# A change to a kernel

A Trainium2 kernel in raw Bass. Each change is traced through the code before it is run; then its result is given, and at the end why.

## The inputs

From the reference program:

~~~python
kernel_name = 'mk_flamingo_gated_d1_seqx_r8_055a3b'
~~~

The reference program's inputs, by name, type and shape:

~~~text
x: float32 [4, 256, 256]
ctx_2048: float32 [4, 256, 256]
g_xattn: float32 [1]
g_ffn: float32 [1]
L0_xattn_ln_w: float32 [256]
L0_xattn_ln_b: float32 [256]
L0_xattn_wq: float32 [2048, 256]
L0_xattn_wq_scale: float32 []
L0_xattn_q_in_scale: float32 [256]
L0_xattn_wqx: float32 [2048, 256]
L0_xattn_wqx_scale: float32 []
L0_xattn_qx_in_scale: float32 [256]
L0_xattn_wk: float32 [1024, 256]
L0_xattn_wk_scale: float32 []
L0_xattn_k_in_scale: float32 [256]
L0_xattn_wv: float32 [1024, 256]
L0_xattn_wv_scale: float32 []
L0_xattn_v_in_scale: float32 [256]
L0_xattn_w_kv_x: float32 [2048, 256]
L0_xattn_qln_w: float32 [128]
L0_xattn_qln_b: float32 [128]
L0_xattn_kln_w: float32 [128]
L0_xattn_kln_b: float32 [128]
L0_xattn_qxln_w: float32 [128]
L0_xattn_qxln_b: float32 [128]
L0_xattn_kxln_w: float32 [128]
L0_xattn_kxln_b: float32 [128]
L0_xattn_wproj: float32 [256, 4096]
L0_xattn_proj_w_scale: float32 []
L0_xattn_proj_in_scale: float32 []
L0_xattn_proj_smooth: float32 [4096]
L0_ffn_w_gate: float32 [256, 8]
L0_ffn_w1: float32 [8, 256, 512]
L0_ffn_w3: float32 [8, 256, 512]
L0_ffn_w2: float32 [8, 512, 256]
~~~

## The kernel

This version passes the check below. Parts that the changes do not touch are left out, as marked.

~~~python
from contextlib import ExitStack
import concourse.bass as bass
from concourse import mybir
P = 128
F32, F32R = mybir.dt.float32, mybir.dt.float32r
BF16, F16, I16 = mybir.dt.bfloat16, mybir.dt.float16, mybir.dt.int16
ALU = mybir.AluOpType
ACT = mybir.ActivationFunctionType
AX = mybir.AxisListType.X
EPS = 1e-5
FP8_MAX = 448.0
GRID = 2.0 ** -8
# ... lines 13 to 18 left out
def attention(nc, x, ctxT, wT, wkvT, wpT, cols, eye, acc, attn_gate, ident, col, half, spare, row_norm):
    B, S, H = x.shape
    T = B * S
    NT = T // P
    KT = H // P
    ST = S // P
    D = P
    G = 8
    BLK = 8 * D
    NC_C = 6
    HC = 2 * S
    es = ExitStack()
    with es:
        def sb(name, shape, dt=F32):
            return es.enter_context(nc.sbuf_tensor(name, shape, dt))
        def sem(name):
            return es.enter_context(nc.semaphore(name))
        def bank(name):
            return es.enter_context(nc.psum_tensor(name, [P, 512], F32))
        inv_in = sb("inv_in", [P, 8])
        inv_smooth = sb("inv_smooth", [P, 32])
        head_w = sb("head_w", [P, 8])
# ... lines 41 to 46 stand in the diff
        start = sb("start", [P, QN + NC_C * D // 2])
        xq = sb("xq", [P, 4, KT, T], F32R)
        ctx_hi = sb("ctx_hi", [P, KT, T], F32R)
        ctx_lo = sb("ctx_lo", [P, KT, T], F32R)
        w_raw = spare[:].rearrange("p (k c) -> p k c", k=KT)
# ... lines 52 to 56 left out
        w_scale = sb("w_scale", [P, KT, 8])
        w_mean = sb("w_mean", [P, KT, NC_C])
# ... lines 59 to 78 left out
        y_bf = sb("y_bf", [P, 2, 2 * S], BF16)
        y16 = sb("y16", [P, 2, 2 * S], F16)
        cq = sb("cq", [P, 2, 2, 2 * S], F32R)
        gate = sb("gate", [P, 4])
        pj_a, pj_b = bank("pj_a"), bank("pj_b")
        s_bank = [bank("s_0"), bank("s_1")]
        t_bank = [bank("t_0"), bank("t_1")]
        o_bank, acc_bank = bank("o_bank"), bank("acc_bank")
        cols_loaded = sem("cols_loaded")
        x_loaded = [sem(f"x_loaded_{c}") for c in range(3)]
        ctx_loaded = [sem(f"ctx_loaded_{c}") for c in range(3)]
        w_loaded, wp_loaded = sem("w_loaded"), sem("wp_loaded")
# ... lines 91 to 97 stand in the diff
        wp_hi_done, wp_ready = sem("wp_hi_done"), sem("wp_ready")
        pj_done, stats_ready, var_eps, rstd_ready, normq_done, normkv_done = (
            sem("pj_done"), sem("stats_ready"), sem("var_eps"), sem("rstd_ready"),
            sem("normq_done"), sem("normkv_done"))
        tq_done, aff_done, qhi_done, khi_done, ksplit_done, qsplit_done, xsplit_done = (
            sem("tq_done"), sem("aff_done"), sem("qhi_done"), sem("khi_done"), sem("ksplit_done"),
            sem("qsplit_done"), sem("xsplit_done"))
        scores_done, max_done, exp_done, rsum_ready, probs_ready = (
            sem("scores_done"), sem("max_done"), sem("exp_done"), sem("rsum_ready"), sem("probs_ready"))
        pt_done, pthi_done, ptlo_done = sem("pt_done"), sem("pthi_done"), sem("ptlo_done")
        pv_done, o_read, clip_done, grid_done, cq_done = (
            sem("pv_done"), sem("o_read"), sem("clip_done"), sem("grid_done"), sem("cq_done"))
        out_done, acc_read = sem("out_done"), sem("acc_read")
        gated, x_reloaded, x1_ready = sem("gated"), sem("x_reloaded"), sem("x1_ready")
        x1_stats, x1_mean, x1_eps, x1_rstd_ready = sem("x1_stats"), sem("x1_mean"), sem("x1_eps"), sem("x1_rstd_ready")
        act_gate, w_meaned, w_scales_ready = sem("act_gate"), sem("w_meaned"), sem("w_scales_ready")
        ones_set, inverted = sem("ones_set"), sem("inverted")
        pool_gate, sync_gate, var_eps0 = sem("pool_gate"), sem("sync_gate"), sem("var_eps0")
        W_DMAS = 6
        U = B * G
# ... lines 118 to 135 stand in the diff
            return not isinstance(unit, int) or unit < U
        def later(g, par, b, by):
# ... lines 138 to 147 stand in the diff
            wkv_v = wkvT.rearrange("(k p) c -> p k c", p=P)
            wp_v = wpT.rearrange("(n p) o -> p n o", p=P)
            def load_w(g):
                for blk, src, at, n in ((0, wq_v, g * 2 * D, 2), (2, wq_v, g * 2 * D + 2 * G * D, 2),
                                        (4, wq_v, g * D + 4 * G * D, 1), (7, wq_v, g * D + 5 * G * D, 1),
                                        (5, wkv_v, g * D, 1), (6, wkv_v, g * D + G * D, 1)):
                    sp.dma_start(w_raw[:, :, blk * D:(blk + n) * D],
                                 src[:, :, bass.ds(at, n * D)]).then_inc(w_loaded, 16)
            def load_wp(g):
                for a in range(2):
                    sp.dma_start(wp_raw[:, 2 * a:2 * a + 2, :],
                                 wp_v[:, bass.ds(g * 2 + a * 2 * G, 2), :]).then_inc(wp_loaded, 16)
            def load_x(c):
                t = slice(*chunks[c])
                sp.dma_start(acc[:, t], x.rearrange("b (s p) h -> p (b s) h", p=P)[:, t]).then_inc(x_loaded[c], 16)
# ... lines 163 to 182 left out
            sp.wait_ge(w_ready, G)
            sp.dma_start(x1, x.rearrange("b (s p) h -> p (b s) h", p=P)).then_inc(x_reloaded, 16)
        @block.tensor
        def _(pe):
            def project_q(v, par, b, st, to=pj_a, free=None):
                n = 2 * v + st if free is None else free
                t0 = (b * ST + st) * P
                if above(n, 0):
                    pe.wait_ge(normq_done, n)
# ... lines 192 to 196 left out
            def project_kv(v, par, b, st, to=pj_b, free=None):
                n = 2 * v + st if free is None else free
                t0 = (b * ST + st) * P
                if above(n, 0):
                    pe.wait_ge(normkv_done, n)
# ... lines 202 to 210 left out
            def scores(u, b, a, st):
# ... lines 212 to 226 left out
            def turn_probs(u, a, st):
# ... lines 228 to 236 left out
            def turn_heads(u, b, i, to=hd_bank):
                if i < 2:
                    pe.wait_ge((normq_done, normkv_done)[i], 2 * u + 2)
                if u > 0:
                    pe.wait_ge(aff_done, 3 * u + i)
# ... lines 242 to 246 left out
            def values(u, b, a):
# ... lines 248 to 274 left out
            def turn_input(c):
                pe.wait_ge(z_ready, c + 1)
                if c == 2:
                    pe.wait_ge(xq_y, 16)
                for k in range(KT):
                    for j, t in enumerate(range(*chunks[c])):
                        to = t_bank[c][:, (k * 2 + j) * P:(k * 2 + j + 1) * P] if c < 2 else t_bank[k][:, j * P:(j + 1) * P]
                        m = pe.transpose(to, acc[:, t, k * P:(k + 1) * P], ident[:])
                m.then_inc(zt_done, 1)
            pe.wait_ge(cols_loaded, 32)
            turn_input(0)
            turn_input(1)
            pe.wait_ge(xq_ready, 8)
            pe.wait_ge(w_ready, 1)
            for n in range(2):
                project_q(0, 0, 0, n, early_banks[n][0], 0)
# ... lines 291 to 307 stand in the diff
                bh = later(g, par, b, 1)[2]
                g1, p1, b1 = later(g, par, b, -1)
                g2, p2, b2 = later(g, par, b, -2)
                if above(u, 0):
                    turn_probs(u - 1, 1, 0)
                scores(u, b, 0, 0)
# ... lines 314 to 322 stand in the diff
                    project_q(u + 2, pv, bv, 0)
                if above(u, 0):
                    turn_probs(u - 1, 1, 1)
                if below(u + 2):
                    project_kv(u + 2, pv, bv, 0)
# ... lines 328 to 337 left out
                if below(u + 2):
                    project_q(u + 2, pv, bv, 1)
                    project_kv(u + 2, pv, bv, 1)
                values(u, b, 0)
                if above(u, 0):
# ... lines 343 to 349 stand in the diff
            values(U - 1, B - 1, 1)
            for st in range(ST):
                out_project(G - 1, 1, B - 1, U - 1, st)
        @block.scalar
        def _(act):
            def square_q(v, st, src=pj_a):
                act.wait_ge(pj_done, 2 * (2 * v + st) + 1)
                for j in range(4):
                    act.activation(sq_junk[:, j, :], src[:, j * D:(j + 1) * D], ACT.Square, scale=float(D) ** -0.5,
                                   accum_out=ssq[:, st, j:j + 1])
            def square_kv(v, b, st, src=pj_b):
                act.wait_ge(pj_done, 2 * (2 * v + st) + 2)
                for j in range(2):
                    act.activation(sq_junk[:, 4 + j, :], src[:, j * D:(j + 1) * D], ACT.Square, scale=float(D) ** -0.5,
                                   accum_out=ssq[:, st, 4 + j:5 + j])
                if st == 0 and above(v, B - 1):
                    act.wait_ge(pv_done, 2 * v - 2 * B + 2)
                act.copy(v_hi[:, b, st, :], src[:, 2 * D:4 * D]).then_inc(stats_ready, 1)
            def exps(u, a, st):
                f = 4 * u + 2 * a + st
                act.wait_ge(max_done, f + 1)
                if above(f, 1):
                    act.wait_ge(pt_done, f - 1)
                for h in range(2):
                    e = act.activation(probs[:, st, h * S:(h + 1) * S], s_bank[st][:, h * S:(h + 1) * S], ACT.Exp,
                                       bias=nmax[:, st, h:h + 1], accum_out=psumm[:, st, h:h + 1])
                e.then_inc(exp_done, 1)
            def probs_hi(u, a, st):
                act.wait_ge(pt_done, 4 * u + 2 * a + st + 1)
                act.copy(pt_hi[:, :, st * P:(st + 1) * P],
                         pt_bank[:].rearrange("p (n s) -> p n s", n=4)).then_inc(pthi_done, 1)
            def affine(u, i, src=hd_bank):
                act.wait_ge(tq_done, 3 * u + i + 1)
                at = (0, 2 * HC, HC)[i]
                for w, c0, n in (((0, 0, HC),), ((2, 0, S), (3, S, S)), ((1, 0, HC),))[i]:
                    m = act.activation(qk[:, at + c0:at + c0 + n], src[:, c0:c0 + n], ACT.Identity,
                                       scale=head_w[:, 2 * w:2 * w + 1], bias=head_w[:, 2 * w + 1:2 * w + 2])
                m.then_inc(aff_done, 1)
            def smooth(g, u, a):
# ... lines 389 to 393 left out
                    act.wait_ge(clip_done, n - 1)
                    if not isinstance(n, int):
                        act.sem_inc(act_gate, 1)
                for h in range(2):
                    m = act.activation(y_bf[:, a, h * S:(h + 1) * S], o_bank[:, h * S:(h + 1) * S], ACT.Copy,
# ... lines 399 to 408 stand in the diff
                act.copy(w_ring[:, par, 0, k, c0:c0 + BLK // 2], w_raw[:, k, c0:c0 + BLK // 2]).then_inc(w_hi_done, 1)
            act.wait_ge(cols_loaded, 32)
            act.activation(gate[:, 0:1], col[:, C_SCAL + S_GX:C_SCAL + S_GX + 1], ACT.Tanh).then_inc(gated, 1)
# ... lines 412 to 419 stand in the diff
                act.wait_ge(ctx_loaded[c], 16)
                t = slice(chunks[c][0] * P, chunks[c][1] * P)
                act.copy(ctx_hi[:, :, t], ctx_raw[:, :, t]).then_inc(ctx_hi_done, 1)
            def square(n):
                v, st = n // ST, n % ST
                if n >= 1:
                    act.wait_ge(stats_ready, n)
                if n >= 2:
                    act.wait_ge(rstd_ready, n - 1)
                square_q(v, st, early_banks[n][0])
                square_kv(v, v, st, early_banks[n][1])
# ... lines 431 to 460 stand in the diff
                    for n in ((c,) if g > 0 else (c, c + 1)):
                        if 0 <= n < 4:
                            weights_hi(g + 1, (g + 1) % 2, n)
            def step(g, par, b):
# ... lines 465 to 483 stand in the diff
                probs_hi(u, 0, 0)
                if below(u + 1):
                    affine(u + 1, 1)
                probs_hi(u, 0, 1)
                exps(u, 1, 0)
                if below(u + 2):
                    square_q(u + 2, 1)
# ... lines 491 to 497 stand in the diff
        @block.vector
        def _(dve):
            def head_bc(r, n):
                return r.rearrange("p (n o) -> p n o", o=1).broadcast_to([P, n, D])
            def normalise_q(v, b, st, src=pj_a):
                dve.wait_ge(rstd_ready, 2 * v + st + 1)
                dve.tensor_tensor(qn[:, b % 2, st, 0:4 * D].rearrange("p (n d) -> p n d", d=D),
                                  src[:].rearrange("p (n d) -> p n d", d=D), head_bc(rstd[:, st, 0:4], 4),
                                  ALU.mult).then_inc(normq_done, 1)
            def normalise_kv(v, b, st, src=pj_b):
                dve.wait_ge(rstd_ready, 2 * v + st + 1)
                dve.tensor_tensor(qn[:, b % 2, st, 4 * D:6 * D].rearrange("p (n d) -> p n d", d=D),
                                  src[:, 0:2 * D].rearrange("p (n d) -> p n d", d=D),
                                  head_bc(rstd[:, st, 4:6], 2), ALU.mult)
                dve.tensor_tensor(v_lo[:, b, st, :], src[:, 2 * D:4 * D], v_hi[:, b, st, :].bitcast(F32),
                                  ALU.subtract).then_inc(normkv_done, 1)
            def split_heads(u, b, i):
                c = slice(*((0, HC), (2 * HC, 3 * HC), (HC, 2 * HC))[i])
                if i == 1:
                    dve.wait_ge(aff_done, 3 * u + 2)
# ... lines 518 to 523 left out
            def row_max(u, a, st):
                dve.wait_ge(scores_done, 4 * u + 2 * a + st + 1)
                dve.tensor_reduce(nmax[:, st, :], s_bank[st][:].rearrange("p (h t) -> p h t", h=2), AX, ALU.max,
                                  negate=True).then_inc(max_done, 1)
            def row_sum(u, a, st):
                dve.wait_ge(exp_done, 4 * u + 2 * a + st + 1)
                dve.reciprocal(rsum[:, st, :], psumm[:, st, :]).then_inc(rsum_ready, 1)
            def probs_lo(u, a, st):
                dve.wait_ge(pthi_done, 4 * u + 2 * a + st + 1)
                c = slice(st * P, (st + 1) * P)
                dve.tensor_tensor(pt_lo[:, :, c], pt_bank[:].rearrange("p (n s) -> p n s", n=4),
                                  pt_hi[:, :, c].bitcast(F32), ALU.subtract).then_inc(ptlo_done, 1)
            def quantise(u, a):
# ... lines 537 to 540 left out
                dve.tensor_scalar(y16[:, a, :], y_bf[:, a, :], -CLIP, CLIP, ALU.max, ALU.min).then_inc(clip_done, 1)
                dve.wait_ge(clip_done, n + 1)
                dve.tensor_scalar(y16[:, a, :].bitcast(I16), y16[:, a, :].bitcast(I16), ROUND7, -ROUND7,
                                  ALU.add, ALU.add).then_inc(grid_done, 1)
            def accumulate(u, b):
                dve.wait_ge(out_done, u + 1)
                a = acc[:, b * ST:(b + 1) * ST, :].rearrange("p s h -> p (s h)")
                if u < B:
                    dve.tensor_copy(a, acc_bank[:]).then_inc(acc_read, 1)
                else:
                    dve.tensor_tensor(a, acc_bank[:], a, ALU.add).then_inc(acc_read, 1)
            def x1_tiles(b):
# ... lines 553 to 555 left out
                dve.wait_ge(acc_read, U - B + b + 1)
                for t in tiles:
                    dve.scalar_tensor_tensor(x1[:, t, :], acc[:, t, :], attn_gate[:, 0:1], x1[:, t, :],
                                             ALU.mult, ALU.add).then_inc(x1_ready, 1)
# ... lines 560 to 565 left out
            def x1_normalise(b):
                dve.wait_ge(x1_rstd_ready, b + 1)
                for t in range(b * ST, (b + 1) * ST):
                    dve.tensor_scalar(acc[:, t, :], x1[:, t, :], x1_mv[:, t, 0:1], x1_rstd[:, t:t + 1],
                                      ALU.subtract, ALU.mult).then_inc(row_norm, 1)
            def sum_weights(g, k):
                dve.wait_ge(w_loaded, 16 * W_DMAS * (g + 1))
                dve.tensor_reduce(w_sum[:, k], w_raw[:, k, 0:NC_C * D].rearrange("p (n d) -> p n d", d=D), AX,
                                  ALU.add).then_inc(w_summed, 1)
                dve.wait_ge(w_summed, KT * g + (1 - k if g == 0 else k) + 1)
                dve.tensor_scalar(w_mean[:, k], w_sum[:, k], -1.0 / D, None, ALU.mult).then_inc(w_meaned, 1)
            def centre_weights(g, k, blocks):
                dve.wait_ge(w_meaned, KT * g + (1 - k if g == 0 else k) + 1)
                for n in blocks:
                    w = w_raw[:, k, n * D:(n + 1) * D]
                    if n < NC_C:
                        m = dve.tensor_scalar(w, w, w_mean[:, k, n:n + 1], w_scale[:, k, n:n + 1], ALU.add, ALU.mult)
                    else:
                        m = dve.tensor_scalar(w, w, w_scale[:, k, n:n + 1], None, ALU.mult)
# ... lines 585 to 595 stand in the diff
                dve.wait_ge(x_loaded[c], 16)
                for t in tiles:
                    dve.bn_stats(stat6[:, t, :], acc[:, t, :]).then_inc(ln_chain, 1)
                dve.wait_ge(ln_chain, tiles[-1] + 1)
                for t in tiles:
                    m = dve.bn_aggr(mv[:, t, :], stat6[:, t, :])
                m.then_inc(ln_stats, 1)
            def row_normalise(c):
                dve.wait_ge(ln_rstd, c + 1)
                for t in range(*chunks[c]):
                    m = dve.tensor_scalar(acc[:, t, :], acc[:, t, :], mv[:, t, 0:1], lnr[:, t:t + 1], ALU.subtract, ALU.mult)
                m.then_inc(z_ready, 1)
# ... lines 608 to 615 stand in the diff
                dve.wait_ge(xq_clip, n + 1)
                dve.tensor_scalar(to, to, ROUND7, -ROUND7, ALU.add, ALU.add).then_inc(xq_grid, 1)
            def quantise_in(first, last):
                for n in range(first, last):
                    clip_in(n)
                    if n > first:
                        round_in(n - 1)
                round_in(last - 1)
            def ctx_rest(c):
                dve.wait_ge(ctx_hi_done, c + 1)
                t = slice(chunks[c][0] * P, chunks[c][1] * P)
                dve.tensor_tensor(ctx_lo[:, :, t], ctx_raw[:, :, t], ctx_hi[:, :, t].bitcast(F32),
                                  ALU.subtract).then_inc(ctx_split, 1)
            dve.memset(half[:], -0.5).then_inc(ones_set, 1)
            dve.memset(w_scale[:], 1.0).then_inc(ones_set, 1)
# ... lines 631 to 638 left out
            dve.tensor_scalar(inv_smooth[:], inv_smooth[:], GRID, None, ALU.mult)
            for i in range(4):
                v = inv_in[:, i * KT:(i + 1) * KT]
                dve.scalar_tensor_tensor(in_scale[:, i * KT:(i + 1) * KT], v, GRID, col[:, C_LNW:C_LNW + KT], ALU.mult, ALU.mult)
                m = dve.scalar_tensor_tensor(in_shift[:, i * KT:(i + 1) * KT], v, GRID, col[:, C_LNB:C_LNB + KT],
# ... lines 644 to 697 stand in the diff
                    centre_weights(g + 2, 0, ((0, 1, 2, 3), (4, 5, 7))[place])
                if b == 0 and g > 0 and g + 1 < G:
                    centre_weights(g + 1, 1, ((0, 1, 2, 3), (4, 5, 7))[place])
# ... lines 701 to 725 stand in the diff
                    for c in ((0, 1) if g == 0 else (2,)):
# ... lines 727 to 733 stand in the diff
                probs_lo(u, 0, 0)
                if below(u + 2):
                    normalise_kv(u + 2, bv, 0)
                row_max(u, 1, 0)
                row_max(u, 1, 1)
# ... lines 739 to 750 left out
                if g + 1 < G and g > 0 and b == 0:
                    for c in (0, 1):
                        weights_lo(g + 1, 1 - par, c)
                if g + 1 < G and b == 1:
# ... lines 755 to 761 stand in the diff
            probs_lo(U - 1, 1, 1)
            x1_tiles(B - 2)
            quantise(U - 1, 1)
            x1_normalise(B - 3)
# ... lines 766 to 770 left out
        def _(pool):
# ... lines 772 to 775 left out
            def power(v, st):
                n = 2 * v + st
                wait(stats_ready, n + 1)
                pool.tensor_scalar(rstd[:, st, 0:6], ssq[:, st, 0:6], EPS, 1.0, ALU.add, ALU.mult).then_inc(var_eps, 1)
                wait(var_eps, n + 1)
                pool.tensor_tensor(rstd[:, st, 0:6], rstd[:, st, 0:6], half[:, 0:6], ALU.pow).then_inc(rstd_ready, 1)
            def scale_probs(u, a, st):
                wait(rsum_ready, 4 * u + 2 * a + st + 1)
                for h in range(2):
                    c = slice(h * S, (h + 1) * S)
                    m = pool.tensor_scalar(probs[:, st, c], probs[:, st, c], rsum[:, st, h:h + 1], 1.0,
                                           ALU.mult, ALU.mult)
                m.then_inc(probs_ready, 1)
            def heads_hi(u, b, i):
                wait(aff_done, 3 * u + i + 1)
                c = slice(i // 2 * HC, (i // 2 + 1) * HC)
                pool.tensor_scalar(qk_hi[:, b % 2, c], qk[:, c], 1.0, 1.0, ALU.mult, ALU.mult).then_inc(qhi_done, 1)
# ... lines 793 to 798 left out
            def x1_power(b):
                pool.wait_ge(x1_mean, (b + 1) * ST)
                r = x1_rstd[:, b * ST:(b + 1) * ST]
                pool.tensor_scalar(r, x1_mv[:, b * ST:(b + 1) * ST, 1], EPS, 1.0, ALU.add, ALU.mult).then_inc(x1_eps, 1)
                pool.wait_ge(x1_eps, b + 1)
                pool.tensor_tensor(r, r, half[:, 0:ST], ALU.pow).then_inc(x1_rstd_ready, 1)
            def wp_hi(g, par, a):
                if a == 0:
                    wait(wp_loaded, 32 * (g + 1))
                    if above(g, 1):
                        wait(out_done, 4 * (g - 1))
                n = slice(2 * a, 2 * a + 2)
                pool.tensor_scalar(wp_ring[:, par, 0, n], wp_raw[:, n], 1.0, 1.0, ALU.mult, ALU.mult).then_inc(wp_hi_done, 1)
            def wp_lo(g, par, a):
                wait(wp_hi_done, 2 * g + a + 1)
                n = slice(2 * a, 2 * a + 2)
                m = pool.tensor_tensor(wp_ring[:, par, 1, n], wp_raw[:, n], wp_ring[:, par, 0, n].bitcast(F32),
                                       ALU.subtract)
                if a == 1:
                    m.then_inc(wp_ready, 1)
            def row_power(c):
                t = slice(*chunks[c])
                pool.wait_ge(ln_stats, c + 1)
# ... lines 822 to 827 stand in the diff
                pool.tensor_scalar(to, y, 1.0 / GRID, 1.0, ALU.mult, ALU.mult).then_inc(xq_ready, 1)
# ... lines 829 to 870 stand in the diff
                if isinstance(u, int) and u == U - 1:
# ... lines 872 to 892 stand in the diff
            x1_power(B - 2)
            widen(U - 1, B - 1, 1)
            x1_power(B - 1)
def experts(nc, w_gate, w1, w3, w2, tables, out, acc, attn_gate, ident, col, half, spare, row_norm, x_hat, row_sum, SLOTS):
    NT, H = acc.shape[1:]
    E, _, I = w1.shape
    KT, IT = H // P, I // P
    TOP = 2
    CAP = 30.0
    es = ExitStack()
    with es:
        def sb(name, shape, dt=F32):
            return es.enter_context(nc.sbuf_tensor(name, shape, dt))
        def sem(name):
            return es.enter_context(nc.semaphore(name))
# ... lines 908 to 926 left out
        before = sb("before", [P, P], BF16)
# ... lines 928 to 961 left out
        gw_loaded, e_loaded = sem("gw_loaded"), sem("e_loaded")
        xnt_turned, xnt_ready = sem("xnt_turned"), sem("xnt_ready")
        logits_done, capped, routed, exped = sem("logits_done"), sem("capped"), sem("routed"), sem("exped")
# ... lines 965 to 976 left out
        def steps(eng, step):
            for n in range(3):
                step(n, n % 2)
            with eng.Fori(0, (SLOTS - 7) // 2) as pair:
                step(2 * pair + 3, 1)
                step(2 * pair + 4, 0)
            for n in range(SLOTS - 4, SLOTS):
                step(n, n % 2)
# ... lines 985 to 1012 left out
        def _(pe):
# ... lines 1014 to 1091 left out
            def step(n, par):
# ... lines 1093 to 1105 left out
        def _(act):
# ... lines 1107 to 1114 left out
            act.activation(cap[:], y_bank[0][:, 0:NT * E].rearrange("p (t e) -> p t e", e=E), ACT.Tanh,
                           scale=1.0 / CAP).then_inc(capped, 1)
# ... lines 1117 to 1125 left out
            def step(n, par):
# ... lines 1127 to 1138 left out
        def _(dve):
# ... lines 1140 to 1222 left out
            def step(n, par):
                dve.wait_ge(silu_done, n + 1)
                dve.wait_ge(h_done, 2 * n + 2)
                if least(n, 2):
                    dve.wait_ge(ht_done, n - 1)
                dve.tensor_tensor(hid[:, par, :], h3_bank[par][:], act_h[:, par, :], ALU.mult).then_inc(hid_ready, 1)
                if least(n, 1):
                    take_y(n - 1, 1 - par)
# ... lines 1231 to 1258 left out
def block_kernel(nc, x, ctxT, wT, wkvT, wpT, cols, eye, w_gate, w1, w3, w2, tables, out):
    B, S, H = x.shape
    slots = slot_count(B * S, w1.shape[0])
    x_hat = nc.dram_tensor("x_hat", [B * S + P, H], F32).ap()
    row_sum = nc.dram_tensor("row_sum", [B * S + P, H], F32).ap()
    with (
        nc.sbuf_tensor("acc", [P, B * S // P, H], F32) as acc,
        nc.sbuf_tensor("attn_gate", [P, 1], F32) as attn_gate,
        nc.sbuf_tensor("ident", [P, P], F32) as ident,
        nc.sbuf_tensor("col", [P, N_COLS], F32) as col,
        nc.sbuf_tensor("half", [P, 8], F32) as half,
        nc.sbuf_tensor("spare", [P, B * S // P * H], F32) as spare,
# ... lines 1271 to 1281 left out
    earlier = np.tril(np.ones((experts, experts), np.float32), -1)
# ... lines 1283 to 1323 left out
~~~

## The check

Each version is built for the chip and then run in the instruction-level simulator with its race detector on. The run must end, and the outputs must be finite and agree with the reference within bounds. A version can fail by a data race, a semaphore race, a deadlock, NaN or inf, wrong values, a read of memory that it has not written, or a refusal by the build. The simulator fills memory that was never written with NaN and refuses most reads of bytes that still belong to an earlier tile.

## Change 1, to the kernel above

~~~diff
--- before.py
+++ after.py
@@ -41,6 +41,7 @@
         stat6 = sb("stat6", [P, NT, 6])
         mv = sb("mv", [P, NT, 2])
         lnr = sb("lnr", [P, NT])
+        ln_mr = sb("ln_mr", [P, NT])
         in_scale = sb("in_scale", [P, 8])
         in_shift = sb("in_shift", [P, 8])
         QN = 2 * ST * NC_C * D
@@ -91,7 +92,7 @@
         consts_ready, ln_stats, ln_chain, ln_rstd = sem("consts_ready"), sem("ln_stats"), sem("ln_chain"), sem("ln_rstd")
         z_ready, zt_done = sem("z_ready"), sem("zt_done")
         xq_y, xq_clip, xq_grid, xq_ready = sem("xq_y"), sem("xq_clip"), sem("xq_grid"), sem("xq_ready")
-        first_centred = sem("first_centred")
+        ln_shift_part, ln_shift = sem("ln_shift_part"), sem("ln_shift")
         ctx_hi_done, ctx_split = sem("ctx_hi_done"), sem("ctx_split")
         w_summed, w_centred = sem("w_summed"), sem("w_centred")
         w_hi_done, w_ready = sem("w_hi_done"), sem("w_ready")
@@ -118,18 +119,20 @@
         pt_bank, hd_bank = t_bank
         early_banks = ((pj_a, pj_b), s_bank, (o_bank, acc_bank), (pj_a, pj_b))
         chunks = ((0, 2), (2, 4), (4, 8))
-        y_bf_all = y_bf[:].rearrange("p a s -> p (a s)")
-        y16_all = y16[:].rearrange("p a s -> p (a s)")
+        homes = (start[:, 0:4 * HC // 2], start[:, QN // 2:QN // 2 + 4 * HC // 2])
         def input_tile(n):
             c = min(n // 8, 2)
-            i, w, slots = n - 8 * c, (chunks[c][1] - chunks[c][0]) * P, 4 if c < 2 else 2
-            typ, k, slot = i // KT, i % KT, i % slots
-            src = t_bank[c][:, k * w:(k + 1) * w] if c < 2 else t_bank[k][:]
-            slot = slice(slot * w, (slot + 1) * w)
+            i, w = n - 8 * c, (chunks[c][1] - chunks[c][0]) * P
+            typ, k = (i // KT, i % KT) if c < 2 else (i % 4, i // 4)
+            if c < 2:
+                src = t_bank[c][:, k * w:(k + 1) * w]
+                y, y_int = (homes[c].bitcast(d)[:, i * w:(i + 1) * w] for d in (BF16, F16))
+            else:
+                src = t_bank[k][:]
+                home = (y_bf, y16)[i % 2]
+                y, y_int = (home[:, i // 2 % 2, :].bitcast(d) for d in (BF16, F16))
             to = xq[:, typ, k, chunks[c][0] * P:chunks[c][1] * P]
-            return c, typ * KT + k, src, y_bf_all[:, slot], y16_all[:, slot], to
-        def slot_users(n):
-            return n - 3 if n < 16 else (14, 16)[n - 16] if n < 18 else n - 1
+            return c, typ * KT + k, src, y, y_int, to
         def above(value, least):
             return not isinstance(value, int) or value > least
         def below(unit):
@@ -138,10 +141,9 @@
             n = b + by
             return (g + n // B, (par + n // B) % 2, n % B)
         block = es.enter_context(nc.Block())
-        def steps(eng, step):
-            for g in range(G):
-                for b in range(B):
-                    step(g, g % 2, b)
+        def steps(step):
+            for u in range(1, U):
+                step(u // B, u // B % 2, u % B)
         @block.sync
         def _(sp):
             wq_v = wT.rearrange("(k p) c -> p k c", p=P)
@@ -291,17 +293,35 @@
                 if n == 0:
                     pe.wait_ge(ctx_split, 1)
                 project_kv(0, 0, 0, n, early_banks[n][1], 0)
-            turn_input(2)
             pe.wait_ge(xq_ready, 16)
             pe.wait_ge(ctx_split, 2)
             project_q(1, 0, 1, 0, o_bank, 0)
             project_kv(1, 0, 1, 0, acc_bank, 0)
-            project_q(1, 0, 1, 1, pj_a, 1)
-            project_kv(1, 0, 1, 1, pj_b, 1)
+            turn_input(2)
             turn_heads(0, 0, 0, s_bank[0])
             turn_heads(0, 0, 1, s_bank[1])
-            pe.wait_ge(xq_y, 24)
-            turn_heads(0, 0, 2)
+            turn_heads(0, 0, 2, pj_b)
+            project_q(1, 0, 1, 1, pj_a, 1)
+            scores(0, 0, 0, 0)
+            scores(0, 0, 0, 1)
+            pe.wait_ge(aff_done, 3)
+            project_kv(1, 0, 1, 1, pj_b, 1)
+            pe.wait_ge(xq_y, 20)
+            turn_probs(0, 0, 0)
+            scores(0, 0, 1, 0)
+            scores(0, 0, 1, 1)
+            turn_probs(0, 0, 1)
+            pe.wait_ge(xq_ready, 24)
+            pe.wait_ge(ctx_split, 3)
+            project_q(2, 0, 2, 0, o_bank, 3)
+            project_kv(2, 0, 2, 0, acc_bank, 3)
+            turn_heads(1, 1, 0)
+            turn_heads(1, 1, 1)
+            project_q(2, 0, 2, 1, pj_a, 4)
+            project_kv(2, 0, 2, 1, pj_b, 4)
+            pe.wait_ge(normq_done, 5)
+            values(0, 0, 0)
+            turn_heads(1, 1, 2)
             def step(g, par, b):
                 u = 4 * g + b
                 gv, pv, bv = later(g, par, b, 2)
@@ -314,9 +334,6 @@
                 scores(u, b, 0, 1)
                 if below(u + 1):
                     turn_heads(u + 1, bh, 0)
-                if u == 0:
-                    pe.wait_ge(xq_ready, 24)
-                    pe.wait_ge(ctx_split, 3)
                 if below(u + 2):
                     if bv == 0:
                         pe.wait_ge(w_ready, gv + 1)
@@ -343,7 +360,7 @@
                     out_project(g1, p1, b1, u - 1, 0)
                 if below(u + 1):
                     turn_heads(u + 1, bh, 2)
-            steps(pe, step)
+            steps(step)
             turn_probs(U - 1, 1, 0)
             out_project(G - 1, 1, B - 2, U - 2, 1)
             turn_probs(U - 1, 1, 1)
@@ -399,10 +416,7 @@
                                        scale=inv_smooth[:, bass.ds(g * 2 + a * 16 + h, 1)])
                 m.then_inc(o_read, 1)
             def weights_hi(g, par, c):
-                if g == 0:
-                    act.wait_ge((w_centred, first_centred)[c // 2], 1)
-                else:
-                    act.wait_ge(w_centred, 2 * g + c // 2)
+                act.wait_ge(w_centred, 2 * g + (1 - c // 2 if g == 0 else c // 2) + 1)
                 if c == 0 and g > 1:
                     act.wait_ge(pj_done, 16 * (g - 1))
                 k, c0 = c // 2, (c % 2) * BLK // 2
@@ -412,8 +426,8 @@
             def affine_in(n):
                 c, col_i, src, to, _, _ = input_tile(n)
                 act.wait_ge(zt_done, c + 1)
-                if n >= 4:
-                    act.wait_ge(xq_clip, slot_users(n))
+                if n >= 20:
+                    act.wait_ge(xq_ready, n - 3)
                 act.activation(to, src, ACT.Identity, scale=in_scale[:, col_i:col_i + 1],
                                bias=in_shift[:, col_i:col_i + 1]).then_inc(xq_y, 1)
             def split_ctx(c):
@@ -431,30 +445,44 @@
             act.wait_ge(consts_ready, 1)
             for n in range(8):
                 affine_in(n)
-            split_ctx(0)
-            for n in range(8, 12):
-                affine_in(n)
+            weights_hi(0, 0, 2)
+            weights_hi(0, 0, 3)
             weights_hi(0, 0, 0)
             weights_hi(0, 0, 1)
-            for n in range(12, 16):
+            split_ctx(0)
+            for n in range(8, 16):
                 affine_in(n)
-            weights_hi(0, 0, 2)
-            weights_hi(0, 0, 3)
             split_ctx(1)
             square(0)
+            square(1)
+            act.wait_ge(ln_shift, 1)
+            for t in range(*chunks[2]):
+                m = act.activation(acc[:, t, :], acc[:, t, :], ACT.Identity, scale=lnr[:, t:t + 1], bias=ln_mr[:, t:t + 1])
+            m.then_inc(z_ready, 1)
             split_ctx(2)
-            square(1)
+            square(2)
+            affine(0, 0, s_bank[0])
+            affine(0, 1, s_bank[1])
+            act.wait_ge(ctx_split, 3)
+            affine(0, 2, pj_b)
             for n in range(16, 20):
                 affine_in(n)
-            act.wait_ge(ctx_split, 2)
-            affine(0, 0, s_bank[0])
-            affine(0, 1, s_bank[1])
+            exps(0, 0, 0)
             for n in range(20, 24):
                 affine_in(n)
-            square(2)
-            act.wait_ge(ctx_split, 3)
-            affine(0, 2)
+            exps(0, 0, 1)
             square(3)
+            probs_hi(0, 0, 0)
+            exps(0, 1, 0)
+            probs_hi(0, 0, 1)
+            exps(0, 1, 1)
+            square_q(2, 0, o_bank)
+            square_kv(2, 2, 0, acc_bank)
+            affine(1, 0)
+            affine(1, 1)
+            square_q(2, 1)
+            square_kv(2, 2, 1)
+            smooth(0, 0, 0)
             def prepare(g, b, place):
                 if g + 1 < G and b < 2:
                     c = 2 * b + place if g > 0 else (b - 1) * 9 + 2 * place
@@ -465,19 +493,20 @@
                 u = 4 * g + b
                 bv = (b + 2) % B
                 g1 = later(g, par, b, -1)[0]
-                if above(u, 0):
-                    affine(u, 2)
+                affine(u, 2)
+                if above(u, 0):
                     probs_hi(u - 1, 1, 0)
                 prepare(g, b, 0)
                 if below(u + 1):
                     affine(u + 1, 0)
-                exps(u, 0, 0)
-                if above(u, 0):
+                if above(u, 0):
+                    exps(u, 0, 0)
                     probs_hi(u - 1, 1, 1)
                 if below(u + 2):
                     square_q(u + 2, 0)
                     square_kv(u + 2, bv, 0)
-                exps(u, 0, 1)
+                if above(u, 0):
+                    exps(u, 0, 1)
                 prepare(g, b, 1)
                 if above(u, 0):
                     smooth(g1, u - 1, 1)
@@ -491,7 +520,7 @@
                     square_kv(u + 2, bv, 1)
                 exps(u, 1, 1)
                 smooth(g, u, 0)
-            steps(act, step)
+            steps(step)
             probs_hi(U - 1, 1, 0)
             probs_hi(U - 1, 1, 1)
             smooth(G - 1, U - 1, 1)
@@ -585,11 +614,11 @@
                 if n == 7:
                     m.then_inc(w_centred, 1)
             def weights_lo(g, par, c):
-                dve.wait_ge(w_hi_done, 4 * g + c + 1)
+                dve.wait_ge(w_hi_done, 4 * g + ((c + 2) % 4 if g == 0 else c) + 1)
                 k, c0 = c // 2, (c % 2) * BLK // 2
                 m = dve.tensor_tensor(w_ring[:, par, 1, k, c0:c0 + BLK // 2], w_raw[:, k, c0:c0 + BLK // 2],
                                       w_ring[:, par, 0, k, c0:c0 + BLK // 2].bitcast(F32), ALU.subtract)
-                if c == 3:
+                if c == (1 if g == 0 else 3):
                     m.then_inc(w_ready, 1)
             def row_stats(c):
                 tiles = range(*chunks[c])
@@ -608,8 +637,6 @@
             def clip_in(n):
                 _, _, _, y, to, _ = input_tile(n)
                 dve.wait_ge(xq_y, n + 1)
-                if n >= 4:
-                    dve.wait_ge(xq_ready, slot_users(n))
                 dve.tensor_scalar(to, y, -CLIP, CLIP, ALU.max, ALU.min).then_inc(xq_clip, 1)
             def round_in(n):
                 to = input_tile(n)[4].bitcast(I16)
@@ -644,54 +671,62 @@
                                              ALU.mult, ALU.mult)
             m.then_inc(consts_ready, 1)
             row_normalise(0)
+            row_stats(1)
             dve.wait_ge(ones_set, 2)
             for i, blks in enumerate(((0, 1), (2, 3), (4,), (7,))):
                 for n in blks:
                     m = dve.tensor_tensor(w_scale[:, :, n], col[:, C_INS + i * KT:C_INS + (i + 1) * KT],
                                           col[:, C_SCAL + i:C_SCAL + i + 1].broadcast_to([P, KT]), ALU.mult)
             m.then_inc(w_scales_ready, 1)
-            row_stats(1)
-            quantise_in(0, 3)
-            row_normalise(1)
-            quantise_in(3, 5)
-            dve.wait_ge(w_scales_ready, 1)
             sum_weights(0, 1)
             sum_weights(0, 0)
-            quantise_in(5, 8)
-            centre_weights(0, 0, (0, 1, 2, 3, 4, 5, 7))
-            ctx_rest(0)
-            quantise_in(8, 10)
+            row_normalise(1)
+            quantise_in(0, 8)
+            weights_lo(0, 0, 2)
+            weights_lo(0, 0, 3)
             weights_lo(0, 0, 0)
             weights_lo(0, 0, 1)
+            ctx_rest(0)
+            quantise_in(8, 16)
             row_stats(2)
-            quantise_in(10, 13)
-            weights_lo(0, 0, 2)
-            weights_lo(0, 0, 3)
-            row_normalise(2)
-            quantise_in(13, 16)
             ctx_rest(1)
             normalise_q(0, 0, 0, early_banks[0][0])
             normalise_kv(0, 0, 0, early_banks[0][1])
-            ctx_rest(2)
             normalise_q(0, 0, 1, early_banks[1][0])
             normalise_kv(0, 0, 1, early_banks[1][1])
-            quantise_in(16, 20)
+            ctx_rest(2)
             split_heads(0, 0, 0)
             split_heads(0, 0, 1)
-            quantise_in(20, 24)
+            split_heads(0, 0, 2)
+            quantise_in(16, 18)
+            row_max(0, 0, 0)
+            row_max(0, 0, 1)
+            quantise_in(18, 20)
+            row_sum(0, 0, 0)
             normalise_q(1, 1, 0, early_banks[2][0])
             normalise_kv(1, 1, 0, early_banks[2][1])
-            split_heads(0, 0, 2)
-            normalise_q(1, 1, 1, early_banks[3][0])
-            normalise_kv(1, 1, 1, early_banks[3][1])
+            quantise_in(20, 24)
+            row_sum(0, 0, 1)
+            probs_lo(0, 0, 0)
+            row_max(0, 1, 0)
+            row_max(0, 1, 1)
+            normalise_q(1, 1, 1)
+            normalise_kv(1, 1, 1)
+            probs_lo(0, 0, 1)
+            row_sum(0, 1, 0)
+            row_sum(0, 1, 1)
+            for k in range(KT):
+                sum_weights(1, k)
+            normalise_q(2, 2, 0, o_bank)
+            normalise_kv(2, 2, 0, acc_bank)
+            split_heads(1, 1, 0)
+            split_heads(1, 1, 1)
             dve.wait_ge(gated, 1)
             dve.tensor_tensor(gate[:, 1:2], col[:, C_SCAL + S_PROJ:C_SCAL + S_PROJ + 1],
                               col[:, C_SCAL + S_PIN:C_SCAL + S_PIN + 1], ALU.mult).then_inc(gated, 1)
             dve.wait_ge(gated, 2)
             dve.tensor_tensor(attn_gate[:], gate[:, 0:1], gate[:, 1:2], ALU.mult).then_inc(gated, 1)
             def prepare(g, b, place):
-                if g == 0 and b == 0:
-                    centre_weights(1, place, (0, 1, 2, 3, 4, 5, 7))
                 if b == 2 and g + 2 < G and place > 0:
                     sum_weights(g + 2, place)
                 if b == 3 and g + 2 < G:
@@ -701,25 +736,24 @@
             def step(g, par, b):
                 u = 4 * g + b
                 bv, bh = (b + 2) % B, (b + 1) % B
-                if u == 0:
-                    for k in range(KT):
-                        sum_weights(1, k)
                 prepare(g, b, 0)
                 if above(u, 0):
                     quantise(u - 1, 0)
-                if below(u + 1) and above(u, 0):
+                if below(u + 1):
                     normalise_q(u + 1, bh, 1)
                 if above(u, 0):
                     probs_lo(u - 1, 1, 0)
-                row_max(u, 0, 0)
-                if below(u + 1) and above(u, 0):
+                if above(u, 0):
+                    row_max(u, 0, 0)
+                if below(u + 1):
                     normalise_kv(u + 1, bh, 1)
-                row_max(u, 0, 1)
+                if above(u, 0):
+                    row_max(u, 0, 1)
                 if above(u, 0):
                     probs_lo(u - 1, 1, 1)
-                row_sum(u, 0, 0)
-                if above(u, 0):
-                    split_heads(u, b, 2)
+                if above(u, 0):
+                    row_sum(u, 0, 0)
+                split_heads(u, b, 2)
                 if below(u + 1):
                     split_heads(u + 1, bh, 0)
                 if g + 1 < G and b == 1:
@@ -727,7 +761,8 @@
                         weights_lo(g + 1, 1 - par, c)
                 if b == 2 and g + 2 < G:
                     sum_weights(g + 2, 0)
-                row_sum(u, 0, 1)
+                if above(u, 0):
+                    row_sum(u, 0, 1)
                 prepare(g, b, 1)
                 if below(u + 2):
                     normalise_q(u + 2, bv, 0)
@@ -755,7 +790,7 @@
                     for c in ((2, 3) if g == 0 else (3,)):
                         weights_lo(g + 1, 1 - par, c)
                 row_sum(u, 1, 1)
-            steps(dve, step)
+            steps(step)
             probs_lo(U - 1, 1, 0)
             quantise(U - 1, 0)
             accumulate(U - 2, B - 2)
@@ -822,6 +857,20 @@
                 pool.tensor_scalar(lnr[:, t], mv[:, t, 1], 1.0 + EPS, EPS * EPS, ALU.mult, ALU.add).then_inc(var_eps0, 1)
                 pool.wait_ge(var_eps0, c + 1)
                 pool.tensor_tensor(lnr[:, t], lnr[:, t], half[:, t], ALU.pow).then_inc(ln_rstd, 1)
+            def row_shift():
+                t = slice(*chunks[2])
+                pool.wait_ge(ln_rstd, 3)
+                pool.tensor_tensor(ln_mr[:, t], mv[:, t, 0], lnr[:, t], ALU.mult).then_inc(ln_shift_part, 1)
+                pool.wait_ge(ln_shift_part, 1)
+                pool.tensor_scalar(ln_mr[:, t], ln_mr[:, t], -1.0, 1.0, ALU.mult, ALU.mult).then_inc(ln_shift, 1)
+            def centre(g, k):
+                pool.wait_ge(w_meaned, KT * g + (1 - k if g == 0 else k) + 1)
+                pool.wait_ge(w_scales_ready, 1)
+                for n in range(NC_C):
+                    w = w_raw[:, k, n * D:(n + 1) * D]
+                    pool.tensor_scalar(w, w, w_mean[:, k, n:n + 1], w_scale[:, k, n:n + 1], ALU.add, ALU.mult)
+                w = w_raw[:, k, 7 * D:8 * D]
+                pool.tensor_scalar(w, w, w_scale[:, k, 7:8], 1.0, ALU.mult, ALU.mult).then_inc(w_centred, 1)
             def widen_in(n):
                 y, to = input_tile(n)[4:]
                 pool.wait_ge(xq_grid, n + 1)
@@ -829,42 +878,46 @@
             pool.wait_ge(ones_set, 1)
             row_power(0)
             row_power(1)
-            for n in range(6):
-                widen_in(n)
-            pool.wait_ge(w_meaned, 1)
-            pool.wait_ge(w_scales_ready, 1)
-            for n in (0, 1, 2, 3, 4, 5):
-                w = w_raw[:, 1, n * D:(n + 1) * D]
-                pool.tensor_scalar(w, w, w_mean[:, 1, n:n + 1], w_scale[:, 1, n:n + 1], ALU.add, ALU.mult)
-            pool.tensor_scalar(w_raw[:, 1, 7 * D:8 * D], w_raw[:, 1, 7 * D:8 * D], w_scale[:, 1, 7:8], 1.0, ALU.mult,
-                               ALU.mult).then_inc(first_centred, 1)
-            for n in range(6, 10):
+            centre(0, 1)
+            centre(0, 0)
+            for n in range(16):
                 widen_in(n)
             row_power(2)
-            for n in range(10, 16):
-                widen_in(n)
+            row_shift()
             power(0, 0)
             pool.wait_ge(normkv_done, 1)
             power(0, 1)
-            for n in range(16, 20):
-                widen_in(n)
+            wp_hi(0, 0, 0)
+            wp_hi(0, 0, 1)
             heads_hi(0, 0, 0)
-            for n in range(20, 24):
-                widen_in(n)
             pool.wait_ge(normkv_done, 2)
             power(1, 0)
             heads_hi(0, 0, 2)
+            for n in range(16, 20):
+                widen_in(n)
+            scale_probs(0, 0, 0)
+            for n in range(20, 24):
+                widen_in(n)
+            scale_probs(0, 0, 1)
+            pool.wait_ge(normkv_done, 3)
             power(1, 1)
+            scale_probs(0, 1, 0)
+            wp_lo(0, 0, 0)
+            power(2, 0)
+            heads_hi(1, 1, 0)
+            centre(1, 0)
+            centre(1, 1)
+            power(2, 1)
+            wp_lo(0, 0, 1)
             def step(g, par, b):
                 u = 4 * g + b
                 b1, bh = (b - 1) % B, (b + 1) % B
                 prep = below(4 * g + 4)
                 if above(u, 0):
                     scale_probs(u - 1, 1, 1)
-                    heads_hi(u, b, 2)
+                heads_hi(u, b, 2)
+                if above(u, 0):
                     widen(u - 1, b1, 0)
-                if u < 2:
-                    wp_hi(0, 0, u)
                 if prep:
                     if b >= 2:
                         wp_hi(g + 1, 1 - par, b - 2)
@@ -872,21 +925,21 @@
                     x1_power(0)
                 if below(u + 1):
                     heads_hi(u + 1, bh, 0)
-                scale_probs(u, 0, 0)
+                if above(u, 0):
+                    scale_probs(u, 0, 0)
                 if below(u + 2):
                     power(u + 2, 0)
-                scale_probs(u, 0, 1)
+                if above(u, 0):
+                    scale_probs(u, 0, 1)
                 if above(u, 0):
                     widen(u - 1, b1, 1)
                 scale_probs(u, 1, 0)
                 if below(u + 2):
                     power(u + 2, 1)
-                if u < 2:
-                    wp_lo(0, 0, u)
                 if prep:
                     if b >= 2:
                         wp_lo(g + 1, 1 - par, b - 2)
-            steps(pool, step)
+            steps(step)
             scale_probs(U - 1, 1, 1)
             widen(U - 1, B - 1, 0)
             x1_power(B - 3)
~~~

### Trace

1. Hunks in diff order.
 - SBUF gains `ln_mr` [P, NT]. Semaphores: `first_centred` goes, `ln_shift_part` and `ln_shift` come.
 - `input_tile` puts chunks 0 and 1 in `start` (`homes`) and chunk 2 in `y_bf`/`y16`, k-major. `slot_users` goes. `steps` starts at u=1.
 - PE: unit 0 and parts of units 1 and 2 move into the prologue, using all the banks.
 - ACT: new `w_centred` counts, block order 2,3,0,1, normalisation of chunk 2, unit 0 unrolled.
 - DVE: group-0 and group-1 centring leaves, `w_ready`/`w_hi_done` are re-indexed, slot waits are removed, unit 0 is unrolled.
 - Pool: `row_shift`, `centre`, early `wp_hi`, unit 0 unrolled.

2. Sizes. The shape of `x` gives NT=8, B=4, ST=2, S=256, KT=2. HC=512 and QN=2·2·6·128=3072. `homes` are fp32 words 0..1023 and 1536..2559, each 2048 two-byte elements: eight tiles of w=256. The last, i=7, ends at 2048, in bounds. `ln_mr` costs 32 bytes per partition and one semaphore is added net; the growth is small.

3. Do the homes collide with another user of `start`? The views are in left-out lines; its size is QN plus half of NC_C·D, which matches `qn` followed by the bf16 `sq_junk`. `normalise_q(0,0,0)` waits `rstd_ready` 1, from `stats_ready` 1, from `pj_done`, and PE issued that after `pe.wait_ge(xq_ready, 8)`, so the reads of home 0 have ended. Parity 1 starts at word 1536; `normalise_q(1,1,0)` depends on `pj_done` 5, issued after `xq_ready` 16. Both homes are drained in time.

4. Chunk 2 slots: n=16..19 take `y_bf[0]`, `y16[0]`, `y_bf[1]`, `y16[1]`, and n=20..23 repeat them. `act.wait_ge(xq_ready, n - 3)` makes n=20 wait 17, which `widen_in(16)` gives, and n=23 wait 20. DVE's clip and round stay in place on equal-width elements. Later `smooth(0,0,0)` writes `y_bf[0]`, behind `values(0,0,0)`, behind `pe.wait_ge(xq_ready, 24)`. Each reuse is covered.

5. Is every operand of chunk 2's new normalisation written first? `row_shift` waits `ln_rstd` 3, multiplies mean by `lnr`, waits `ln_shift_part` 1, negates, and increments `ln_shift`. ACT waits `ln_shift` 1 and computes x·r−m·r, the old value up to rounding. The bn_stats reads of `acc` precede through `ln_stats` 3. Its `z_ready` increment is the third; DVE's first two come earlier in that chain, since `row_stats(2)` follows both `row_normalise` calls. `turn_input(2)` waits 3. The operands are SBUF, legal for Pool and ACT.

6. Weight counts. `sum_weights(0,1)` then `(0,0)` give `w_meaned` 1, 2; `centre(0,1)` waits 1 and `centre(0,0)` waits 2, giving `w_centred` 1, 2. ACT waits 1,1 for c=2,3 and 2,2 for c=0,1. DVE waits `w_hi_done` 1,2,3,4 in the order 2,3,0,1, and `w_ready` fires at c=1, its last. Group 1: `w_meaned` 3, 4; `w_centred` 3, 4; ACT waits 2+k+1 = 3, 4. Group 2 waits 5, 6.

7. Can DVE's later `w_centred` increments meet a wait meant for Pool's? Group-2 centring follows its load into `w_raw`; the SP lines that gate it are left out. DVE itself runs `weights_lo(1, ...)` at b=1, before b=3's `centre_weights(2,0)`, and `weights_lo` waits on `w_hi_done` up to 8, so ACT's waits up to 4 have passed. DVE's dropped `w_scales_ready` wait is replaced along the same route, Pool's `centre` having waited for it.

8. PSUM in the prologue.
 - s_0 and s_1 take turned heads after `normq_done` 2 and `normkv_done` 2, which follow ACT's squares of them.
 - pj_b takes `turn_heads(0,0,2,pj_b)` with `normkv_done` 2 already seen; the next write, `project_kv(1,...,1)`, follows `pe.wait_ge(aff_done, 3)`.
 - t_0 carries k=0 of chunk 2, read by n=16..19; `turn_probs(0,0,0)` follows `xq_y` 20. t_1 is read by n=20..23; `turn_heads(1,1,0)` follows `xq_ready` 24.
 - o_bank and acc_bank take unit 2 after `normq_done` 3 and `normkv_done` 3. `values(0,0,0)` waits `normq_done` 5, the reader of o_bank. `out_project` of unit 0 comes in step 1 behind `project_kv(3,...,0)`, which waits `normkv_done` 6.
 The Trainium skill's PSUM page makes any two engines on one bank and quadrant a collision; each handover here has a semaphore.

9. ACT's old `ctx_split` 2 wait before `affine(0,0)` is gone. `square(2)` precedes it and waits `pj_done` 5 and 6; PE issued those after `ctx_split` 2. The wait for 3 before `affine(0,2)` stays.

10. Deadlock, following the new prologue.
 - Pool reaches `power(0,0)` after `row_shift`, which needs `row_stats(2)`; DVE issues that before its first `normalise_q`.
 - ACT: `square(1)`, `ln_shift`, `square(2)`, affines. `turn_input(2)` then runs, and `normq_done` 2 needs only `power(0,1)`.
 - `row_max(0,0,0)` follows `quantise_in(16,18)`, which needs `xq_y` 18, issued by ACT before `exps(0,0,0)`.
 - ACT's n=20 needs `xq_ready` 17, and n=23 needs `xq_ready` 20: DVE's grid 20 comes after `row_max(0,0,1)`, needing `scores_done` 2, already queued on PE. No cycle.
 - `scale_probs(0,0,0)` sits before `widen_in(20)`; its `rsum_ready` 1 needs `exp_done` 1, given before ACT's n=20.
 - `power(1,1)` needs `square(3)`, needing `pj_done` 8, needing `aff_done` 3: done.
 - `turn_probs(0,0,1)` needs `probs_lo(0,0,0)`, behind `probs_hi(0,0,0)`, after `square(3)`.
 - `power(2,0)` needs `pj_done` 9 and 10, behind `normq_done` 3. `heads_hi(1,1,0)` needs `aff_done` 4. `centre(1,0)` needs `w_meaned` 3, issued earlier on DVE.

11. Was any of step(0) lost? ACT's `prepare` with g=0, b=0 gives c=-9 and -7, no work. DVE's group-1 centring is now Pool's. Both `wp_hi` and both `wp_lo` calls, `split_heads(1,1,0/1)`, `square` and `power` for unit 2, and `turn_heads(1,1,0..2)` are present. `scale_probs(0,1,1)`, `affine(1,2)` and `heads_hi(1,1,2)` come first in step 1. `pj_done` runs 1..12 in the order its waits expect.

12. `wp_hi(0,0,·)` runs earlier, after `normkv_done` 1. `wp_loaded` guards the load; SP's gating of it and any alias of `wp_ring` are in left-out lines, so nothing follows either way.

13. Reused scalars: `exps(0,1,0)` rewrites `psumm[0]` after `max_done` 3, behind DVE's `row_sum(0,0,0)`. `row_sum(0,1,0)` rewrites `rsum[0]` after `exp_done` 3, behind `pt_done` 1 and `probs_ready` 1. `square_q(2,0)` rewrites `ssq[0]` behind `normq_done` 3, hence after `power(1,0)`.

14. Weighing: no fault met in the printed lines. The riskiest new access is the quantise homes in `qn`'s bytes, closed by `pe.wait_ge(xq_ready, 8)` and `pe.wait_ge(xq_ready, 16)`. The remainder of doubt is aliasing in left-out lines. The forecast is a pass.

Verdict before the run: it passes the check (chance of passing: 77 in 100).

### Result

The version passed the check. It also gave the right result on a Trainium2 chip.

## Why change 1 passed

A near version failed with a data race:

~~~text
PsumBankConflict: PSUM bank conflict (core 0): PE WRITE(pj_b) and the earlier Activation READ(pj_b) both use PSUM bank 1, partitions 0-31, and nothing orders them: the earlier instruction is Activation instruction #53 and engine PE is only synchronized with Activation instructions through #52.
Prior Instruction I-5179 : ACT Activation wait:S[tq_done]>=3 out=[dt.float32@shared_set+1536:[[2560, 128], [1, 512]]] in=[dt.float32@pj_b_set:[[512, 128], [1, 512]], dt.float32@head_w_set+3:[[8, 128], [1, 1]], dt.float32@head_w_set+2:[[8, 128], [1, 1]], 0] func=ActivationFunctionType.Identity  update:S[aff_done]++1
[cut]
~~~

From that version to this one:

~~~diff
--- before.py
+++ after.py
@@ -305,4 +305,5 @@
             scores(0, 0, 0, 0)
             scores(0, 0, 0, 1)
+            pe.wait_ge(aff_done, 3)
             project_kv(1, 0, 1, 1, pj_b, 1)
             pe.wait_ge(xq_y, 20)
~~~

The place most easily broken is the bank `pj_b` in the new PE prologue. Unit 0's third head turn now goes there through `turn_heads(0, 0, 2, pj_b)`, and ACT reads it in `affine(0, 2, pj_b)`. Soon after, PE overwrites the bank with `project_kv(1, 0, 1, 1, pj_b, 1)`. That call's own printed wait is only `normkv_done` 1, which says nothing about the affine read. The line `pe.wait_ge(aff_done, 3)` just before it closes the gap, since `affine(0, 2, pj_b)` gives the third `aff_done`.

The near version lacks exactly that line, and its message names the pair of accesses. PE's WRITE of `pj_b` meets an earlier Activation READ which waits `tq_done` 3, uses `head_w` words 2 and 3 and increments `aff_done`. Those operands are `affine(0, 2)`, where `w` is 1. PE was synchronised with Activation only through #52, likely the end of `affine(0, 1)`, by way of the scores waits in left-out lines. Instruction #53 was left unordered.

The deciding rule is in the message, and the Trainium skill's PSUM page agrees: two engines on one bank and quadrant at once collide, and the hardware does not arbitrate. No chip run of the near version is shown.

The trace in hindsight. The forecast was right, and step 8 decided it: it names the `pj_b` reuse and the wait for `aff_done` 3, the very line whose absence failed the near version. Step 3 rested on the left-out views of `start`, step 10 partly on the unprinted waits of `scores` and `turn_probs`, and step 12 left SP's gating of the `wp_raw` load and any alias of `wp_ring` open. The check found no race or deadlock there; the separate chip run gave the right result.

To carry over. When a prologue borrows a PSUM bank for an extra tile, check that the next PE write to that bank waits on the last reader of the borrowed tile, because the writer's usual wait may cover only the bank's ordinary reader, as `normkv_done` 1 does here for `pj_b`.
